# Reordered projection and output schedule, earlier DMA issue across heads, and bias building in head 0 divided between GpSimd and VectorE

A Trainium2 kernel in raw Bass, reviewed for correctness before it was run.

## The reference

~~~python
import numpy as np
import jax
import jax.numpy as jnp
def _softmax(x, axis=-1):
    return jax.nn.softmax(x, axis=axis)
def _gelu(x):
    return jax.nn.gelu(x, approximate=True)
def _silu(x):
    return jax.nn.silu(x)
def _sigmoid(x):
    return jax.nn.sigmoid(x)
def _layernorm(x, axis=-1, eps=1e-05):
    m = jnp.mean(x, axis=axis, keepdims=True)
    v = jnp.var(x, axis=axis, keepdims=True)
    return (x - m) / jnp.sqrt(v + eps)
def _scatter_add(tgt, idx, src, axis=0):
    return tgt.at[idx].add(src)
def _segment_sum(src, seg, n):
    return jax.ops.segment_sum(src, seg, n)
kernel_name = 'mk_adj_resnorm_d1_adj_r2_0a16bd'
def setup_inputs(seed: int=0):
    np.random.seed(seed)
    _w = jnp.asarray
    def _rec_inputs():
        import jax
        import jax.numpy as jnp
        _gk = jax.random.key(seed)
        x = -0.000929 + 1 * jax.random.normal(jax.random.fold_in(_gk, 1), (2048, 256), jnp.float32)
        _w = (1.0 + jnp.arange(2048, dtype=jnp.float32)) ** (-0.5)
        _w = _w / _w.mean()
        _pij = jnp.clip(0.000976562 * _w[:, None] * _w[None, :], 0.0, 1.0)
        _a = jax.random.uniform(jax.random.fold_in(_gk, 2), (2048, 2048)) < _pij
        _af = _a.astype(jnp.float32)
        _af = _af * jax.random.uniform(jax.random.fold_in(_gk, 3), (2048, 2048), jnp.float32, 0.05, 5.22011)
        adj = _af
        return (x, adj)
    x, adj = _rec_inputs()
    def _L0_gnn_setup():
        import jax, jax.numpy as jnp
        import numpy as np
        N = 1024
        HID = 256
        H = 8
        key = jax.random.key(seed)
        ks = jax.random.split(key, 8)
        x = jax.random.normal(ks[0], (N, HID), dtype=jnp.float32)
        sp = jax.random.normal(ks[1], (N, N), dtype=jnp.float32)
        zero_mask = jax.random.uniform(ks[2], (N, N)) < 0.2
        spatial_encoding = jnp.where(zero_mask, 0.0, sp)
        edge_encoding = jax.random.normal(ks[3], (N, N), dtype=jnp.float32)
        s = 1.0 / np.sqrt(HID)
        Wq = jax.random.normal(ks[4], (HID, HID * H), dtype=jnp.float32) * s
        Wk = jax.random.normal(ks[5], (HID, HID * H), dtype=jnp.float32) * s
        Wv = jax.random.normal(ks[6], (HID, HID * H), dtype=jnp.float32) * s
        Wout = jax.random.normal(ks[7], (HID * H, HID), dtype=jnp.float32) * (1.0 / np.sqrt(HID * H))
        return {'x': x, 'spatial_encoding': spatial_encoding, 'edge_encoding': edge_encoding, 'Wq': Wq, 'Wk': Wk, 'Wv': Wv, 'Wout': Wout}
    _L0_gnn_all = _L0_gnn_setup()
    _L0_gnn_in = {k: v for k, v in _L0_gnn_all.items() if k in ('Wq', 'Wk', 'Wv', 'Wout')}
    del _L0_gnn_all
    return {'x': x, 'adj': adj, 'L0_gnn_Wq': _L0_gnn_in['Wq'], 'L0_gnn_Wk': _L0_gnn_in['Wk'], 'L0_gnn_Wv': _L0_gnn_in['Wv'], 'L0_gnn_Wout': _L0_gnn_in['Wout']}
def reference(x, adj, L0_gnn_Wq, L0_gnn_Wk, L0_gnn_Wv, L0_gnn_Wout):
    import jax
    import jax.numpy as jnp
    def _L0_gnn_ref(x, spatial_encoding, edge_encoding, Wq, Wk, Wv, Wout):
        import jax, jax.numpy as jnp
        import numpy as np
        N = 1024
        HID = 256
        H = 8
        n, d = x.shape
        h = Wq.shape[1] // d
        scale = d ** (-0.5)
        q = (x @ Wq).reshape(h, n, d)
        k = (x @ Wk).reshape(h, n, d)
        v = (x @ Wv).reshape(h, n, d)
        a = jnp.einsum('hnd,hmd->hnm', q, k) * scale
        a = a + spatial_encoding + edge_encoding
        mask = spatial_encoding == 0.0
        a = jnp.where(mask, -1000000.0, a)
        a = jax.nn.softmax(a, axis=-1)
        a = jnp.where(mask, 0.0, a)
        out = jnp.einsum('hnm,hmd->hnd', a, v)
        out = out.transpose(1, 0, 2).reshape(n, h * d)
        return out @ Wout
    x = _layernorm(x + _L0_gnn_ref(x, adj, adj, L0_gnn_Wq, L0_gnn_Wk, L0_gnn_Wv, L0_gnn_Wout), axis=-1)
    return x
_drawn_inputs = setup_inputs
def setup_inputs(seed=0):
    import zlib
    import numpy as np
    out = dict(_drawn_inputs(seed))
    spreads = {}
    factors = {}
    for name, (base, spread) in spreads.items():
        noise = np.random.default_rng([zlib.crc32(name.encode()), seed]).standard_normal(out[name].shape)
        drawn = base * np.exp(spread * noise) if base else spread * noise
        out[name] = jnp.asarray(drawn.astype(out[name].dtype))
    for name, factor in factors.items():
        out[name] = (out[name] * factor).astype(out[name].dtype)
    return out
~~~

## The kernel before

This version passed the check below.

~~~python
from contextlib import ExitStack
import numpy as np
import concourse.bass as bass
from concourse import mybir
ALU = mybir.AluOpType
ACT = mybir.ActivationFunctionType
AX = mybir.AxisListType
F32 = mybir.dt.float32
F32R = mybir.dt.float32r
P = 128
HIDDEN = 256
HEADS = 8
N = 2048
ROWS = N // HEADS
BLOCKS = N // ROWS
KC = HIDDEN // P
TILES = N // P
GROUP = 4
GROUPS = TILES // GROUP
GN = GROUP * P
BANK = 512
CHUNKS = N // BANK
HALF = N // 2
HJ = HALF // BLOCKS
EPS = 1e-5
MASKED = -1.0e6
BIG = -(2.0 ** 100)
NONE = -1.0e38
Q_SCALE = HIDDEN ** -0.5 / 2
UNITS = ([("v", c) for c in range(BLOCKS)] + [("q", c) for c in range(2, BLOCKS)]
         + [("k", c) for c in range(BLOCKS)] + [("q", c) for c in range(2)])
NU = len(UNITS)
AHEAD = list(range(NU - BLOCKS - 2, NU))
RING = 6
RAW = 3
SPLIT = 2
BIAS = 4
PT = 3
MASKS = 2
def schedule():
    steps = []
    for g in range(GROUPS):
        units = iter(range(BLOCKS))
        for i in range(GROUP):
            for m in range(CHUNKS):
                steps.append(("score", g, i, m))
                if g == 0 and m % 2:
                    steps.append(("unit", next(units)))
        if g == 0:
            steps.append(("wout",))
        if g < GROUPS - 1:
            steps += [("unit", BLOCKS + 2 * g), ("unit", BLOCKS + 2 * g + 1)]
        else:
            steps += [("x", kc) for kc in range(KC)]
        if g:
            steps += [("out", g - 1, b) for b in range(2)]
        ahead = iter(AHEAD if g == GROUPS - 1 else [])
        steps += [("turn", g, j) for j in range(PT - 1)]
        for j in range(TILES):
            if j + PT - 1 < TILES:
                steps.append(("turn", g, j + PT - 1))
            steps.append(("weigh", g, j))
            if j % 2 and j < TILES:
                steps += [("unit", k) for k in [next(ahead, None)] if k is not None]
        steps += [("unit", k) for k in ahead]
    return steps + [("out", GROUPS - 1, b) for b in range(2)]
HEAD = schedule()
START = [("x", kc) for kc in range(KC)] + [("unit", k) for k in AHEAD]
HANDED = ("score", "unit", "x", "out", "turn")
HALVED = ("unit", "x", "turn")
def numbers(steps, kinds):
    return {s: n for n, s in enumerate([s for s in steps if s[0] in kinds])}
BANK_NO, START_BANK_NO = numbers(HEAD, HANDED), numbers(START, HANDED)
HI_NO, START_HI_NO = numbers(HEAD, HALVED), numbers(START, HALVED)
BANKS, START_BANKS = len(BANK_NO), len(START_BANK_NO)
HIS, START_HIS = len(HI_NO), len(START_HI_NO)
START_UNITS = len(AHEAD)
assert BANKS % RING == 0 and START_BANKS % RING == 0 and NU % RAW == 0 and NU % SPLIT == 0
def build(nc, x, adj, wq, wk, wv, wout, out):
    adj_rows = adj.rearrange("(s p c) m -> c s p m", p=P, c=BLOCKS)
    x_rows = x.rearrange("(s p c) d -> c p s d", p=P, c=BLOCKS)
    out_rows = out.rearrange("(s p c) d -> c p s d", p=P, c=BLOCKS)
    weights = {"q": wq, "k": wk, "v": wv}
    bias_kept = nc.dram_tensor("bias_kept", (TILES, P, N), F32, kind="Internal").ap()
    with ExitStack() as ctx:
        def sb(name, shape, dt=F32):
            return ctx.enter_context(nc.sbuf_tensor(name, shape, dt))
        def sem(name):
            return ctx.enter_context(nc.semaphore(name))
        kt = sb("kt", [P, 2, KC, N], F32R)
        vv = sb("vv", [P, 2, TILES, HIDDEN], F32R)
        qt = sb("qt", [P, 2, KC, GN], F32R)
        xt = sb("xt", [P, 2, KC, ROWS], F32R)
        pt = sb("pt", [P, PT, 2, GN], F32R)
        ot = sb("ot", [P, 2, KC, GN], F32R)
        w_split = sb("w_split", [P, SPLIT, 2, KC, HIDDEN], F32R)
        wout_split = sb("wout_split", [P, 2, KC, HIDDEN], F32R)
        w_raw = sb("w_raw", [P, RAW, KC, HIDDEN])
        wout_raw = sb("wout_raw", [P, KC, HIDDEN])
        x_raw = sb("x_raw", [P, ROWS // P, HIDDEN])
        bias = sb("bias", [P, BIAS, N])
        mask = sb("mask", [P, MASKS, HALF])
        probs = sb("probs", [P, GROUP, N])
        y = sb("y", [P, TILES, HIDDEN])
        ident = sb("ident", [P, P])
        maxima = sb("maxima", [P, CHUNKS])
        top = sb("top", [P, 1])
        shift = sb("shift", [P, GROUP])
        masked_sum = sb("masked_sum", [P, TILES, 2])
        unmasked = sb("unmasked", [P, 1])
        floor = sb("floor", [P, TILES])
        masked = sb("masked", [P, TILES])
        exp_sum = sb("exp_sum", [P, GROUP])
        masked_arg = sb("masked_arg", [P, GROUP])
        masked_exp = sb("masked_exp", [P, GROUP])
        masked_part = sb("masked_part", [P, GROUP])
        denom = sb("denom", [P, GROUP])
        inv_denom = sb("inv_denom", [P, GROUP])
        stats = sb("stats", [P, TILES, 6])
        moments = sb("moments", [P, TILES, 2])
        var_eps = sb("var_eps", [P, TILES])
        std = sb("std", [P, TILES])
        inv_std = sb("inv_std", [P, TILES])
        ring = ctx.enter_context(nc.psum_tensor("ring", [P, RING, BANK], F32))
        ot_acc = ctx.enter_context(nc.psum_tensor("ot_acc", [P, KC, BANK], F32))
        y_loaded = sem("y_loaded")
        x_loaded = sem("x_loaded")
        wout_loaded = sem("wout_loaded")
        wout_hi_ready = sem("wout_hi_ready")
        wout_ready = sem("wout_ready")
        w_loaded = [sem(f"w_loaded{s}") for s in range(RAW)]
        w_hi_ready = sem("w_hi_ready")
        w_ready = sem("w_ready")
        adj_loaded = [sem(f"adj_loaded{s}") for s in range(4)]
        mask_ready = sem("mask_ready")
        mask_counted = sem("mask_counted")
        bias_ready = sem("bias_ready")
        bias_stored = [sem(f"bias_stored{s}") for s in range(2)]
        bias_loaded = [sem(f"bias_loaded{s}") for s in range(BIAS)]
        bias_used = sem("bias_used")
        ident_ready = sem("ident_ready")
        bank_full = sem("bank_full")
        bank_free = sem("bank_free")
        hi_ready = sem("hi_ready")
        shift_ready = sem("shift_ready")
        exp_ready = sem("exp_ready")
        masked_arg_ready = sem("masked_arg_ready")
        masked_exp_ready = sem("masked_exp_ready")
        ot_full = sem("ot_full")
        ot_hi_ready = sem("ot_hi_ready")
        ot_ready = sem("ot_ready")
        step = sem("step")
        first_step = sem("first_step")
        pool_step = sem("pool_step")
        dve_gate = sem("dve_gate")
        var_ready = sem("var_ready")
        std_ready = sem("std_ready")
        out_ready = sem("out_ready")
        stored = sem("stored")
        def bank_no(h, s):
            return START_BANK_NO[s] + 1 if h is None else h * BANKS + (START_BANKS + BANK_NO[s] + 1)
        def hi_no(h, s):
            return START_HI_NO[s] + 1 if h is None else h * HIS + (START_HIS + HI_NO[s] + 1)
        def unit_no(h, k):
            return AHEAD.index(k) + 1 if h is None else h * NU + (START_UNITS + k + 1)
        def unit_slot(h, k, slots):
            return (AHEAD.index(k) if h is None else START_UNITS + k) % slots
        def unit_loads(h, k):
            n = AHEAD.index(k) if h is None else START_UNITS + k
            return (n // RAW + 1) * 16 if h is None else h * (NU // RAW * 16) + (n // RAW + 1) * 16
        def bank_of(h, s):
            return ring[:, (START_BANK_NO if h is None else BANK_NO)[s] % RING, :]
        def two(ap):
            return ap.rearrange("p (a b) -> p a b", a=2)
        def split_of(h, s):
            if s[0] == "x":
                return [xt[:, part, s[1], :] for part in range(2)], bank_of(h, s)[:, 0:ROWS], 1.0
            if s[0] == "turn":
                return [pt[:, s[2] % PT, part, :] for part in range(2)], bank_of(h, s), 1.0
            kind, c = UNITS[s[1]]
            if kind == "k":
                dst = [kt[:, part, :, c * ROWS:(c + 1) * ROWS] for part in range(2)]
            elif kind == "v":
                dst = [vv[:, part, 2 * c:2 * c + 2, :] for part in range(2)]
            else:
                dst = [qt[:, part, :, c % 2 * ROWS:(c % 2 + 1) * ROWS] for part in range(2)]
            return dst, two(bank_of(h, s)), Q_SCALE if kind == "q" else 1.0
        def tile_ends(s):
            return s[0] == "score" and s[3] == CHUNKS - 1
        def bias_slot(first, t):
            return bias[:, t % 2 if first else t % BIAS, :]
        def adj_slot(k):
            return bias[:, 2 + k % 4 // 2, k % 2 * HALF:(k % 2 + 1) * HALF]
        block = ctx.enter_context(nc.Block())
        @block.sync
        def _(sp):
            def load_x(first_row):
                sp.dma_start(x_raw[:, :, :], x[bass.ds(first_row, ROWS), :].rearrange(
                    "(s p) d -> p s d", p=P)).then_inc(x_loaded, 16)
            def load_unit(h, k):
                kind, c = UNITS[k]
                sp.wait_ge(w_ready, unit_no(h, k))
                sp.dma_start(w_raw[:, unit_slot(h, k, RAW), :, :], weights[kind].rearrange(
                    "(k p) n -> p k n", p=P)[:, :, c * HIDDEN:(c + 1) * HIDDEN]
                             ).then_inc(w_loaded[unit_slot(h, k, RAW)], 16)
            def load_adj(k):
                if k >= 4:
                    sp.wait_ge(bias_ready, k - 3)
                sp.dma_start(adj_slot(k), adj_rows[k // 4, k // 2 % 2, :, k % 2 * HALF:(k % 2 + 1) * HALF]
                             ).then_inc(adj_loaded[k % 4], 16)
            def store_bias(t):
                sp.wait_ge(bias_ready, 2 * t + 2)
                sp.dma_start(bias_kept[t], bias_slot(True, t)).then_inc(bias_stored[t % 2], 16)
            def load_bias(h, t):
                sp.wait_ge(bias_used, h * TILES + t + 1)
                sp.dma_start(bias_slot(False, t), bias_kept[t]).then_inc(bias_loaded[t % BIAS], 16)
            def head(h, first):
                if not first:
                    for t in range(BIAS):
                        load_bias(h, t)
                sp.wait_ge(bank_full, h * BANKS + START_BANKS)
                load_x(((h + 1) % HEADS) * ROWS)
                sp.wait_ge(wout_ready, h + 1)
                sp.dma_start(wout_raw[:, :, :], wout[bass.ds(h * HIDDEN, HIDDEN), :].rearrange(
                    "(k p) n -> p k n", p=P)).then_inc(wout_loaded, 16)
                for k in range(RAW + SPLIT):
                    load_unit(h, k)
                for s in HEAD:
                    if s[0] == "unit" and s[1] + RAW + SPLIT < NU:
                        load_unit(h, s[1] + RAW + SPLIT)
                    if tile_ends(s):
                        t = GROUP * s[1] + s[2]
                        if first:
                            store_bias(t)
                            if t + 2 < TILES:
                                load_adj(2 * t + 4)
                                load_adj(2 * t + 5)
                        elif t + BIAS < TILES:
                            load_bias(h, t + BIAS)
            load_x(0)
            for n, k in enumerate(AHEAD):
                load_unit(None, k)
                if n in (2, 3, 4, 5):
                    load_adj(n - 2)
            for c in range(BLOCKS):
                sp.dma_start(y[:, 2 * c:2 * c + 2, :], x_rows[c]).then_inc(y_loaded, 16)
            head(0, True)
            for s in range(2):
                sp.wait_ge(bias_stored[s], 16 * (TILES // 2))
            sp.wait_ge(bias_used, BIAS + TILES)
            with sp.Fori(1, HEADS) as h:
                head(h, False)
            for c in range(BLOCKS):
                sp.wait_ge(out_ready, c + 1)
                sp.dma_start(out_rows[c], y[:, 2 * c:2 * c + 2, :]).then_inc(stored, 16)
            sp.wait_ge(stored, 16 * BLOCKS)
        @block.gpsimd
        def _(pool):
            def lo_unit(h, k):
                s, r = unit_slot(h, k, SPLIT), unit_slot(h, k, RAW)
                pool.wait_ge(w_hi_ready, unit_no(h, k))
                nc.gpsimd.tensor_tensor(w_split[:, s, 1, :, :], w_raw[:, r, :, :],
                                        w_split[:, s, 0, :, :].bitcast(F32), ALU.subtract).then_inc(w_ready, 1)
            def add_bias(t):
                for k in (2 * t, 2 * t + 1):
                    pool.wait_ge(mask_counted, k + 1)
                    if t >= 2 and k % 2 == 0:
                        pool.wait_ge(bias_used, BIAS + t - 1)
                        pool.wait_ge(bias_stored[t % 2], 16 * (t // 2))
                    dst = bias_slot(True, t).rearrange("p (c i) -> p c i", c=BLOCKS)
                    nc.gpsimd.tensor_tensor(
                        dst[:, :, k % 2 * HJ:(k % 2 + 1) * HJ],
                        adj_slot(k).rearrange("p (i c) -> p c i", c=BLOCKS),
                        mask[:, k % MASKS, :].rearrange("p (i c) -> p c i", c=BLOCKS),
                        ALU.add).then_inc(bias_ready, 1)
            def head(h, first):
                for k in range(SPLIT):
                    lo_unit(h, k)
                for s in HEAD:
                    if s[0] == "unit" and s[1] + SPLIT < NU:
                        lo_unit(h, s[1] + SPLIT)
                    elif s[0] == "wout":
                        pool.wait_ge(wout_hi_ready, h + 1)
                        nc.gpsimd.tensor_tensor(wout_split[:, 1, :, :], wout_raw[:, :, :],
                                                wout_split[:, 0, :, :].bitcast(F32), ALU.subtract
                                                ).then_inc(wout_ready, 1)
                    elif first and tile_ends(s) and GROUP * s[1] + s[2] + 2 < TILES:
                        add_bias(GROUP * s[1] + s[2] + 2)
            nc.gpsimd.memset(ident[:, :], 0.0).then_inc(pool_step, 1)
            pool.wait_ge(pool_step, 1)
            nc.gpsimd.affine_select(out=ident[:, :], in_=ident[:, :], compare_op=ALU.not_equal, fill=1.0, base=0,
                                    pattern=[[-1, P]], channel_multiplier=1).then_inc(ident_ready, 1)
            pool.sem_inc(w_ready, RAW)
            pool.sem_inc(wout_ready, 1)
            for n, k in enumerate(AHEAD):
                lo_unit(None, k)
                if n in (4, 8):
                    add_bias(n // 4 - 1)
            head(0, True)
            with pool.Fori(1, HEADS) as h:
                head(h, False)
        @block.scalar
        def _(act):
            def hi_unit(h, k):
                s, r = unit_slot(h, k, SPLIT), unit_slot(h, k, RAW)
                act.wait_ge(w_loaded[r], unit_loads(h, k))
                nc.scalar.activation(w_split[:, s, 0, :, :], w_raw[:, r, :, :], ACT.Copy).then_inc(w_hi_ready, 1)
            def hi_part(h, s):
                dst, src, factor = split_of(h, s)
                act.wait_ge(bank_full, bank_no(h, s))
                nc.scalar.activation(dst[0], src, ACT.Copy, scale=factor).then_inc(hi_ready, 1)
            def count(t):
                for k in (2 * t, 2 * t + 1):
                    act.wait_ge(mask_ready, k + 1)
                    nc.scalar.activation(mask[:, k % MASKS, :], mask[:, k % MASKS, :], ACT.Copy,
                                         accum_out=masked_sum[:, t, k % 2:k % 2 + 1]).then_inc(mask_counted, 1)
            def head(h, first):
                for k in range(SPLIT):
                    hi_unit(h, k)
                for s in HEAD:
                    if s[0] in HALVED:
                        hi_part(h, s)
                    if s[0] == "unit" and s[1] + SPLIT < NU:
                        hi_unit(h, s[1] + SPLIT)
                    elif s[0] == "wout":
                        act.wait_ge(wout_loaded, h * 16 + 16)
                        nc.scalar.activation(wout_split[:, 0, :, :], wout_raw[:, :, :], ACT.Copy
                                             ).then_inc(wout_hi_ready, 1)
                    elif tile_ends(s):
                        g, i = s[1], s[2]
                        t = GROUP * g + i
                        if first and t + 2 < TILES:
                            count(t + 2)
                        act.wait_ge(shift_ready, h * TILES + t + 1)
                        nc.scalar.activation(probs[:, i, :], probs[:, i, :], ACT.Exp, bias=shift[:, i:i + 1],
                                             scale=2.0, accum_out=exp_sum[:, i:i + 1]).then_inc(exp_ready, 1)
                        if i == GROUP - 1:
                            act.wait_ge(masked_arg_ready, h * GROUPS + g + 1)
                            nc.scalar.activation(masked_exp[:, :], masked_arg[:, :], ACT.Exp
                                                 ).then_inc(masked_exp_ready, 1)
                    elif s[0] == "weigh" and s[2] == TILES - 1:
                        for dc in range(KC):
                            act.wait_ge(ot_full, h * (GROUPS * KC) + s[1] * KC + dc + 1)
                            nc.scalar.activation(ot[:, 0, dc, :], ot_acc[:, dc, :], ACT.Copy
                                                 ).then_inc(ot_hi_ready, 1)
            for k in AHEAD[:SPLIT]:
                hi_unit(None, k)
            for n, s in enumerate(START):
                hi_part(None, s)
                if s[0] == "unit" and s[1] + SPLIT < NU:
                    hi_unit(None, s[1] + SPLIT)
                if n in (3, 6):
                    count(n // 3 - 1)
            head(0, True)
            with act.Fori(1, HEADS) as h:
                head(h, False)
            act.wait_ge(var_ready, 1)
            nc.scalar.activation(std[:, :], var_eps[:, :], ACT.Sqrt).then_inc(std_ready, 1)
        @block.tensor
        def _(pe):
            def product(dst, lhs, rhs, first, last):
                nc.tensor.matmul(dst, lhs(1), rhs(0), start=first, stop=False)
                nc.tensor.matmul(dst, lhs(0), rhs(1), start=False, stop=False)
                return nc.tensor.matmul(dst, lhs(0), rhs(0), start=False, stop=last)
            def turn_x(bank, kc):
                for n in range(ROWS // P):
                    last = nc.tensor.transpose(bank[:, n * P:(n + 1) * P], x_raw[:, n, kc * P:(kc + 1) * P],
                                               ident[:, :])
                return last
            def project(h, bank, k):
                pe.wait_ge(w_ready, unit_no(h, k) + RAW)
                w = w_split[:, unit_slot(h, k, SPLIT)]
                for b in range(2):
                    cut = slice(b * P, (b + 1) * P)
                    for kc in range(KC):
                        def of_x(part, cols=slice(0, ROWS)):
                            return xt[:, part, kc, cols]
                        def of_w(part, cols=slice(0, HIDDEN)):
                            return w[:, part, kc, cols]
                        if UNITS[k][0] == "v":
                            last = product(two(bank)[:, b, :], lambda n: of_x(n, cut), of_w, kc == 0, kc == KC - 1)
                        else:
                            last = product(two(bank)[:, b, :], lambda n: of_w(n, cut), of_x, kc == 0, kc == KC - 1)
                return last
            def score(h, first, bank, g, i, m):
                if i == m == 0:
                    if g:
                        pe.wait_ge(bank_free, bank_no(h, ("unit", BLOCKS + 2 * g - 1)) + RING)
                    else:
                        pe.wait_ge(bank_free, h * BANKS + (START_BANKS + RING - (0 if first else 2)))
                for dc in range(KC):
                    last = product(bank, lambda n: qt[:, n, dc, i * P:(i + 1) * P],
                                   lambda n: kt[:, n, dc, m * BANK:(m + 1) * BANK], dc == 0, dc == KC - 1)
                return last
            def out_product(h, bank, g, b):
                if b == 0:
                    pe.wait_ge(ot_ready, h * (GROUPS * KC) + (g + 1) * KC)
                    pe.wait_ge(wout_ready, h + 2)
                for n in range(2):
                    cut = slice((2 * b + n) * P, (2 * b + n + 1) * P)
                    for dc in range(KC):
                        last = product(two(bank)[:, n, :], lambda part: ot[:, part, dc, cut],
                                       lambda part: wout_split[:, part, dc, :], dc == 0, dc == KC - 1)
                return last
            def turn_probs(h, bank, g, j):
                for i in range(GROUP):
                    if j == 0:
                        pe.wait_ge(exp_ready, h * TILES + GROUP * g + i + 1)
                    last = nc.tensor.transpose(bank[:, i * P:(i + 1) * P], probs[:, i, j * P:(j + 1) * P],
                                               ident[:, :])
                return last
            def weigh(h, g, j):
                pe.wait_ge(bank_free, bank_no(h, ("turn", g, j)) + RING)
                for dc in range(KC):
                    last = product(ot_acc[:, dc, :], lambda n: vv[:, n, j, dc * P:(dc + 1) * P],
                                   lambda n: pt[:, j % PT, n, :], j == 0, j == TILES - 1)
                    if j == TILES - 1:
                        last.then_inc(ot_full, 1)
            def run(h, steps, first=True):
                for s in steps:
                    if s[0] in HANDED:
                        bank = bank_of(h, s)
                        pe.wait_ge(bank_free, bank_no(h, s))
                    if s[0] == "x":
                        if s[1] == 0:
                            pe.wait_ge(x_loaded, 16 if h is None else h * 16 + 32)
                        turn_x(bank, s[1]).then_inc(bank_full, 1)
                    elif s[0] == "unit":
                        if s[1] == AHEAD[0]:
                            pe.wait_ge(bank_free, bank_no(h, ("x", KC - 1)) + RING)
                        project(h, bank, s[1]).then_inc(bank_full, 1)
                    elif s[0] == "score":
                        score(h, first, bank, *s[1:]).then_inc(bank_full, 1)
                    elif s[0] == "out":
                        out_product(h, bank, *s[1:]).then_inc(bank_full, 1)
                    elif s[0] == "turn":
                        turn_probs(h, bank, *s[1:]).then_inc(bank_full, 1)
                    elif s[0] == "weigh":
                        weigh(h, *s[1:])
            pe.wait_ge(ident_ready, 1)
            run(None, START)
            run(0, HEAD)
            with pe.Fori(1, HEADS) as h:
                run(h, HEAD, False)
        @block.vector
        def _(dve):
            GROUP_STEPS = 3
            STEPS = GROUPS * GROUP_STEPS
            made = [0]
            def own(ins):
                made[0] += 1
                ins.then_inc(first_step, 1)
                dve.wait_ge(first_step, made[0])
            def lo_part(h, s):
                dst, src, factor = split_of(h, s)
                dve.wait_ge(hi_ready, hi_no(h, s))
                nc.vector.scalar_tensor_tensor(out=dst[1], in0=src, scalar=factor, in1=dst[0].bitcast(F32),
                                               op0=ALU.mult, op1=ALU.subtract).then_inc(bank_free, 1)
            def write_masks(t):
                for k in (2 * t, 2 * t + 1):
                    dve.wait_ge(adj_loaded[k % 4], (k // 4 + 1) * 16)
                    if k >= MASKS:
                        dve.wait_ge(bias_ready, k - MASKS + 1)
                    nc.vector.tensor_scalar(mask[:, k % MASKS, :], adj_slot(k), 0.0, BIG, ALU.is_equal, ALU.mult
                                            ).then_inc(mask_ready, 1)
            def find_floor(t):
                dve.wait_ge(mask_counted, 2 * t + 2)
                own(nc.vector.tensor_scalar(unmasked[:, :], masked_sum[:, t, 0:1], masked_sum[:, t, 1:2], 0.0,
                                            ALU.add, ALU.is_equal))
                own(nc.vector.tensor_scalar(floor[:, t:t + 1], unmasked[:, :], NONE, MASKED / 2, ALU.mult, ALU.min))
            def bias_scores(h, first, s):
                g, i, m = s[1:]
                t = GROUP * g + i
                if m == 0:
                    if first:
                        find_floor(t)
                        dve.wait_ge(bias_ready, 2 * t + 2)
                    else:
                        dve.wait_ge(bias_loaded[t % BIAS], h * (TILES // BIAS * 16)
                                    + (t // BIAS + 1 - TILES // BIAS) * 16)
                dve.wait_ge(bank_full, bank_no(h, s))
                dve.sem_inc(dve_gate, 1)
                cut = slice(m * BANK, (m + 1) * BANK)
                nc.vector.tensor_tensor_reduce(probs[:, i, cut], bank_of(h, s), bias_slot(first, t)[:, cut],
                                               1.0, floor[:, t:t + 1], ALU.add, ALU.max, maxima[:, m:m + 1]
                                               ).then_inc(bank_free, 1)
                if m < CHUNKS - 1:
                    return
                dve.wait_ge(bank_free, bank_no(h, s) + RING)
                nc.vector.tensor_reduce(top[:, :], maxima[:, :], AX.X, ALU.max).then_inc(bias_used, 1)
                dve.wait_ge(bias_used, h * TILES + (t + 1 + BIAS))
                nc.vector.tensor_scalar(shift[:, i:i + 1], top[:, :], -2.0, None, ALU.mult).then_inc(shift_ready, 1)
                if first and t + 2 < TILES:
                    write_masks(t + 2)
                if i == GROUP - 1:
                    dve.wait_ge(shift_ready, h * TILES + GROUP * (g + 1))
                    nc.vector.tensor_scalar(masked_arg[:, :], shift[:, :], MASKED, 0.0, ALU.add, ALU.min
                                            ).then_inc(masked_arg_ready, 1)
            def invert_denominators(h, first, g):
                tiles = slice(GROUP * g, GROUP * (g + 1))
                if first:
                    own(nc.vector.tensor_tensor(masked[:, tiles], masked_sum[:, tiles, 0], masked_sum[:, tiles, 1],
                                                ALU.add))
                    own(nc.vector.tensor_scalar(masked[:, tiles], masked[:, tiles], 1.0 / BIG, None, ALU.mult))
                dve.wait_ge(masked_exp_ready, h * GROUPS + g + 1)
                nc.vector.tensor_tensor(masked_part[:, :], masked[:, tiles], masked_exp[:, :], ALU.mult
                                        ).then_inc(step, 1)
                dve.wait_ge(step, h * STEPS + g * GROUP_STEPS + 1)
                dve.wait_ge(exp_ready, h * TILES + GROUP * (g + 1))
                nc.vector.tensor_tensor(denom[:, :], masked_part[:, :], exp_sum[:, :], ALU.add).then_inc(step, 1)
                dve.wait_ge(step, h * STEPS + g * GROUP_STEPS + 2)
                nc.vector.reciprocal(inv_denom[:, :], denom[:, :]).then_inc(step, 1)
            def add_output(h, s):
                g, b = s[1:]
                dve.wait_ge(step, h * STEPS + (g + 1) * GROUP_STEPS)
                dve.wait_ge(bank_full, bank_no(h, s))
                for n in range(2):
                    i = 2 * b + n
                    rows = y[:, GROUP * g + i, :]
                    last = nc.vector.scalar_tensor_tensor(
                        out=rows, in0=two(bank_of(h, s))[:, n, :], scalar=inv_denom[:, i:i + 1], in1=rows,
                        op0=ALU.mult, op1=ALU.add)
                last.then_inc(bank_free, 1)
            def split_output(h, g):
                for dc in range(KC):
                    dve.wait_ge(ot_hi_ready, h * (GROUPS * KC) + g * KC + dc + 1)
                    nc.vector.scalar_tensor_tensor(out=ot[:, 1, dc, :], in0=ot_acc[:, dc, :], scalar=1.0,
                                                   in1=ot[:, 0, dc, :].bitcast(F32), op0=ALU.mult,
                                                   op1=ALU.subtract).then_inc(ot_ready, 1)
            def head(h, first):
                for s in HEAD:
                    if s[0] in HALVED:
                        lo_part(h, s)
                    elif s[0] == "score":
                        bias_scores(h, first, s)
                    elif s[0] == "out":
                        add_output(h, s)
                    elif s[0] == "weigh" and s[2] == TILES - 1:
                        invert_denominators(h, first, s[1])
                        split_output(h, s[1])
            dve.sem_inc(bank_free, RING)
            dve.sem_inc(bias_used, BIAS)
            for n, s in enumerate(START):
                lo_part(None, s)
                if n in (2, 5):
                    write_masks(n // 3)
            dve.wait_ge(y_loaded, 16 * BLOCKS)
            head(0, True)
            with dve.Fori(1, HEADS) as h:
                head(h, False)
            done = HEADS * STEPS
            dve.wait_ge(bank_free, HEADS * BANKS + START_BANKS + RING)
            for t in range(TILES):
                nc.vector.bn_stats(stats[:, t, :], y[:, t, :]).then_inc(step, 1)
            for t in range(TILES):
                dve.wait_ge(step, done + t + 1)
                nc.vector.bn_aggr(moments[:, t, :], stats[:, t, :]).then_inc(step, 1)
            dve.wait_ge(step, done + 2 * TILES)
            nc.vector.tensor_scalar(var_eps[:, :], moments[:, :, 1], EPS, None, ALU.add).then_inc(var_ready, 1)
            dve.wait_ge(std_ready, 1)
            nc.vector.reciprocal(inv_std[:, :], std[:, :]).then_inc(step, 1)
            dve.wait_ge(step, done + 2 * TILES + 1)
            for t in range(TILES):
                last = nc.vector.tensor_scalar(y[:, t, :], y[:, t, :], moments[:, t, 0:1], inv_std[:, t:t + 1],
                                               ALU.subtract, ALU.mult)
                if t % 2:
                    last.then_inc(out_ready, 1)
def kernel(x, adj, L0_gnn_Wq, L0_gnn_Wk, L0_gnn_Wv, L0_gnn_Wout):
    import concourse.bacc as bacc
    from concourse.bass_utils import run_bass_kernel_spmd
    nc = bacc.Bacc("TRN2", target_bir_lowering=False, num_devices=1)
    arrays = {"x": x, "adj": adj, "wq": L0_gnn_Wq, "wk": L0_gnn_Wk, "wv": L0_gnn_Wv, "wout": L0_gnn_Wout}
    arrays = {name: np.ascontiguousarray(a) for name, a in arrays.items()}
    aps = [nc.dram_tensor(name, a.shape, mybir.dt.from_np(a.dtype), kind="ExternalInput").ap()
           for name, a in arrays.items()]
    out = nc.dram_tensor("out", (N, HIDDEN), F32, kind="ExternalOutput").ap()
    build(nc, *aps, out)
    return run_bass_kernel_spmd(nc, [arrays], core_ids=[0]).results[0]["out"]
~~~

## The change

The change spreads the projection units over each head so that TensorE always has independent work while softmax results are pending. V units 6 and 7 and the output products are interleaved with the first transposes, and the next head's x is turned after group 2. The sync engine issues the next head's bias and weight loads during the tail of the current head. In head 0 the adjacency bias halves are made by both GpSimd and VectorE, each with its own ready semaphore.

~~~diff
--- before.py
+++ after.py
@@ -26,10 +26,10 @@
 MASKED = -1.0e6
 BIG = -(2.0 ** 100)
 NONE = -1.0e38
 Q_SCALE = HIDDEN ** -0.5 / 2
-UNITS = ([("v", c) for c in range(BLOCKS)] + [("q", c) for c in range(2, BLOCKS)]
-         + [("k", c) for c in range(BLOCKS)] + [("q", c) for c in range(2)])
+UNITS = ([("v", c) for c in range(6)] + [("q", 2), ("q", 3)] + [("v", c) for c in range(6, BLOCKS)]
+         + [("q", c) for c in range(4, BLOCKS)] + [("k", c) for c in range(BLOCKS)] + [("q", 0), ("q", 1)])
 NU = len(UNITS)
 AHEAD = list(range(NU - BLOCKS - 2, NU))
 RING = 6
 RAW = 3
@@ -37,34 +37,30 @@
 BIAS = 4
 PT = 3
 MASKS = 2
 def schedule():
+    units = iter(range(NU))
+    def unit():
+        return ("unit", next(units))
     steps = []
     for g in range(GROUPS):
-        units = iter(range(BLOCKS))
         for i in range(GROUP):
             for m in range(CHUNKS):
                 steps.append(("score", g, i, m))
-                if g == 0 and m % 2:
-                    steps.append(("unit", next(units)))
-        if g == 0:
-            steps.append(("wout",))
-        if g < GROUPS - 1:
-            steps += [("unit", BLOCKS + 2 * g), ("unit", BLOCKS + 2 * g + 1)]
-        else:
+                if g == 0 and m % 2 and (i, m) < (GROUP - 1, 0):
+                    steps.append(unit())
+        steps += [("wout",)] if g == 0 else []
+        steps += [unit(), unit()]
+        steps += [("out", g - 1, 0) if g else unit(), ("turn", g, 0)]
+        steps += [("out", g - 1, 1) if g else unit(), ("turn", g, 1)]
+        for j in range(TILES):
+            steps += [("turn", g, j + PT - 1)] if j + PT - 1 < TILES else []
+            steps.append(("weigh", g, j))
+            if g == GROUPS - 1 and j % 2 and j < 12:
+                steps.append(unit())
+        if g == GROUPS - 2:
             steps += [("x", kc) for kc in range(KC)]
-        if g:
-            steps += [("out", g - 1, b) for b in range(2)]
-        ahead = iter(AHEAD if g == GROUPS - 1 else [])
-        steps += [("turn", g, j) for j in range(PT - 1)]
-        for j in range(TILES):
-            if j + PT - 1 < TILES:
-                steps.append(("turn", g, j + PT - 1))
-            steps.append(("weigh", g, j))
-            if j % 2 and j < TILES:
-                steps += [("unit", k) for k in [next(ahead, None)] if k is not None]
-        steps += [("unit", k) for k in ahead]
-    return steps + [("out", GROUPS - 1, b) for b in range(2)]
+    return steps + [("unit", k) for k in units] + [("out", GROUPS - 1, b) for b in range(2)]
 HEAD = schedule()
 START = [("x", kc) for kc in range(KC)] + [("unit", k) for k in AHEAD]
 HANDED = ("score", "unit", "x", "out", "turn")
 HALVED = ("unit", "x", "turn")
@@ -133,9 +129,9 @@
         w_ready = sem("w_ready")
         adj_loaded = [sem(f"adj_loaded{s}") for s in range(4)]
         mask_ready = sem("mask_ready")
         mask_counted = sem("mask_counted")
-        bias_ready = sem("bias_ready")
+        bias_ready = {"pool": sem("bias_ready_pool"), "dve": sem("bias_ready_dve")}
         bias_stored = [sem(f"bias_stored{s}") for s in range(2)]
         bias_loaded = [sem(f"bias_loaded{s}") for s in range(BIAS)]
         bias_used = sem("bias_used")
         ident_ready = sem("ident_ready")
@@ -190,8 +186,24 @@
         def bias_slot(first, t):
             return bias[:, t % 2 if first else t % BIAS, :]
         def adj_slot(k):
             return bias[:, 2 + k % 4 // 2, k % 2 * HALF:(k % 2 + 1) * HALF]
+        def maker(k):
+            return "dve" if k % 2 or k < 4 else "pool"
+        def wait_for_bias(eng, k, own=None):
+            if maker(k) != own:
+                eng.wait_ge(bias_ready[maker(k)], sum(maker(n) == maker(k) for n in range(k + 1)))
+        def add_bias(eng, k):
+            t = k // 2
+            eng.wait_ge(mask_counted, k + 1)
+            if t >= 2:
+                eng.wait_ge(bias_used, BIAS + t - 1)
+                eng.wait_ge(bias_stored[t % 2], 16 * (t // 2))
+            dst = bias_slot(True, t).rearrange("p (c i) -> p c i", c=BLOCKS)
+            eng.tensor_tensor(dst[:, :, k % 2 * HJ:(k % 2 + 1) * HJ],
+                              adj_slot(k).rearrange("p (i c) -> p c i", c=BLOCKS),
+                              mask[:, k % MASKS, :].rearrange("p (i c) -> p c i", c=BLOCKS),
+                              ALU.add).then_inc(bias_ready[maker(k)], 1)
         block = ctx.enter_context(nc.Block())
         @block.sync
         def _(sp):
             def load_x(first_row):
@@ -204,53 +216,66 @@
                     "(k p) n -> p k n", p=P)[:, :, c * HIDDEN:(c + 1) * HIDDEN]
                              ).then_inc(w_loaded[unit_slot(h, k, RAW)], 16)
             def load_adj(k):
                 if k >= 4:
-                    sp.wait_ge(bias_ready, k - 3)
+                    wait_for_bias(sp, k - 4)
                 sp.dma_start(adj_slot(k), adj_rows[k // 4, k // 2 % 2, :, k % 2 * HALF:(k % 2 + 1) * HALF]
                              ).then_inc(adj_loaded[k % 4], 16)
             def store_bias(t):
-                sp.wait_ge(bias_ready, 2 * t + 2)
+                for k in (2 * t, 2 * t + 1):
+                    wait_for_bias(sp, k)
                 sp.dma_start(bias_kept[t], bias_slot(True, t)).then_inc(bias_stored[t % 2], 16)
             def load_bias(h, t):
                 sp.wait_ge(bias_used, h * TILES + t + 1)
                 sp.dma_start(bias_slot(False, t), bias_kept[t]).then_inc(bias_loaded[t % BIAS], 16)
-            def head(h, first):
-                if not first:
-                    for t in range(BIAS):
-                        load_bias(h, t)
+            def begin(h):
                 sp.wait_ge(bank_full, h * BANKS + START_BANKS)
                 load_x(((h + 1) % HEADS) * ROWS)
                 sp.wait_ge(wout_ready, h + 1)
                 sp.dma_start(wout_raw[:, :, :], wout[bass.ds(h * HIDDEN, HIDDEN), :].rearrange(
                     "(k p) n -> p k n", p=P)).then_inc(wout_loaded, 16)
-                for k in range(RAW + SPLIT):
-                    load_unit(h, k)
-                for s in HEAD:
-                    if s[0] == "unit" and s[1] + RAW + SPLIT < NU:
-                        load_unit(h, s[1] + RAW + SPLIT)
-                    if tile_ends(s):
-                        t = GROUP * s[1] + s[2]
-                        if first:
-                            store_bias(t)
-                            if t + 2 < TILES:
-                                load_adj(2 * t + 4)
-                                load_adj(2 * t + 5)
-                        elif t + BIAS < TILES:
-                            load_bias(h, t + BIAS)
+            def feed(h, s, first=False):
+                if s[0] == "unit" and s[1] + RAW + SPLIT < NU:
+                    load_unit(h, s[1] + RAW + SPLIT)
+                if tile_ends(s):
+                    t = GROUP * s[1] + s[2]
+                    if first:
+                        store_bias(t)
+                        if t + 2 < TILES:
+                            load_adj(2 * t + 4)
+                            load_adj(2 * t + 5)
+                    elif t + BIAS < TILES:
+                        load_bias(h, t + BIAS)
+            last_scores = HEAD.index(("score", GROUPS - 1, GROUP - 1, CHUNKS - 1))
+            before, behind = HEAD[:last_scores + 1], HEAD[last_scores + 1:]
             load_x(0)
             for n, k in enumerate(AHEAD):
                 load_unit(None, k)
-                if n in (2, 3, 4, 5):
-                    load_adj(n - 2)
+                if n in (1, 2, 3, 4):
+                    load_adj(n - 1)
             for c in range(BLOCKS):
                 sp.dma_start(y[:, 2 * c:2 * c + 2, :], x_rows[c]).then_inc(y_loaded, 16)
-            head(0, True)
+            for k in range(RAW + SPLIT):
+                load_unit(0, k)
+            begin(0)
+            for s in before:
+                feed(0, s, True)
             for s in range(2):
                 sp.wait_ge(bias_stored[s], 16 * (TILES // 2))
             sp.wait_ge(bias_used, BIAS + TILES)
             with sp.Fori(1, HEADS) as h:
-                head(h, False)
+                coming = iter(range(BIAS))
+                for s in behind:
+                    feed(h - 1, s)
+                    if s[0] == "turn" and s[2] < BIAS:
+                        load_bias(h, next(coming))
+                for k in range(RAW + SPLIT):
+                    load_unit(h, k)
+                begin(h)
+                for s in before:
+                    feed(h, s)
+            for s in behind:
+                feed(HEADS - 1, s)
             for c in range(BLOCKS):
                 sp.wait_ge(out_ready, c + 1)
                 sp.dma_start(out_rows[c], y[:, 2 * c:2 * c + 2, :]).then_inc(stored, 16)
             sp.wait_ge(stored, 16 * BLOCKS)
@@ -260,20 +285,8 @@
                 s, r = unit_slot(h, k, SPLIT), unit_slot(h, k, RAW)
                 pool.wait_ge(w_hi_ready, unit_no(h, k))
                 nc.gpsimd.tensor_tensor(w_split[:, s, 1, :, :], w_raw[:, r, :, :],
                                         w_split[:, s, 0, :, :].bitcast(F32), ALU.subtract).then_inc(w_ready, 1)
-            def add_bias(t):
-                for k in (2 * t, 2 * t + 1):
-                    pool.wait_ge(mask_counted, k + 1)
-                    if t >= 2 and k % 2 == 0:
-                        pool.wait_ge(bias_used, BIAS + t - 1)
-                        pool.wait_ge(bias_stored[t % 2], 16 * (t // 2))
-                    dst = bias_slot(True, t).rearrange("p (c i) -> p c i", c=BLOCKS)
-                    nc.gpsimd.tensor_tensor(
-                        dst[:, :, k % 2 * HJ:(k % 2 + 1) * HJ],
-                        adj_slot(k).rearrange("p (i c) -> p c i", c=BLOCKS),
-                        mask[:, k % MASKS, :].rearrange("p (i c) -> p c i", c=BLOCKS),
-                        ALU.add).then_inc(bias_ready, 1)
             def head(h, first):
                 for k in range(SPLIT):
                     lo_unit(h, k)
                 for s in HEAD:
@@ -284,19 +297,17 @@
                         nc.gpsimd.tensor_tensor(wout_split[:, 1, :, :], wout_raw[:, :, :],
                                                 wout_split[:, 0, :, :].bitcast(F32), ALU.subtract
                                                 ).then_inc(wout_ready, 1)
                     elif first and tile_ends(s) and GROUP * s[1] + s[2] + 2 < TILES:
-                        add_bias(GROUP * s[1] + s[2] + 2)
+                        add_bias(nc.gpsimd, 2 * (GROUP * s[1] + s[2]) + 4)
             nc.gpsimd.memset(ident[:, :], 0.0).then_inc(pool_step, 1)
             pool.wait_ge(pool_step, 1)
             nc.gpsimd.affine_select(out=ident[:, :], in_=ident[:, :], compare_op=ALU.not_equal, fill=1.0, base=0,
                                     pattern=[[-1, P]], channel_multiplier=1).then_inc(ident_ready, 1)
             pool.sem_inc(w_ready, RAW)
             pool.sem_inc(wout_ready, 1)
-            for n, k in enumerate(AHEAD):
+            for k in AHEAD:
                 lo_unit(None, k)
-                if n in (4, 8):
-                    add_bias(n // 4 - 1)
             head(0, True)
             with pool.Fori(1, HEADS) as h:
                 head(h, False)
         @block.scalar
@@ -348,9 +359,9 @@
             for n, s in enumerate(START):
                 hi_part(None, s)
                 if s[0] == "unit" and s[1] + SPLIT < NU:
                     hi_unit(None, s[1] + SPLIT)
-                if n in (3, 6):
+                if n in (4, 7):
                     count(n // 3 - 1)
             head(0, True)
             with act.Fori(1, HEADS) as h:
                 head(h, False)
@@ -384,9 +395,9 @@
                 return last
             def score(h, first, bank, g, i, m):
                 if i == m == 0:
                     if g:
-                        pe.wait_ge(bank_free, bank_no(h, ("unit", BLOCKS + 2 * g - 1)) + RING)
+                        pe.wait_ge(bank_free, bank_no(h, ("unit", UNITS.index(("q", 2 * g + 1)))) + RING)
                     else:
                         pe.wait_ge(bank_free, h * BANKS + (START_BANKS + RING - (0 if first else 2)))
                 for dc in range(KC):
                     last = product(bank, lambda n: qt[:, n, dc, i * P:(i + 1) * P],
@@ -459,9 +470,9 @@
             def write_masks(t):
                 for k in (2 * t, 2 * t + 1):
                     dve.wait_ge(adj_loaded[k % 4], (k // 4 + 1) * 16)
                     if k >= MASKS:
-                        dve.wait_ge(bias_ready, k - MASKS + 1)
+                        wait_for_bias(dve, k - MASKS, "dve")
                     nc.vector.tensor_scalar(mask[:, k % MASKS, :], adj_slot(k), 0.0, BIG, ALU.is_equal, ALU.mult
                                             ).then_inc(mask_ready, 1)
             def find_floor(t):
                 dve.wait_ge(mask_counted, 2 * t + 2)
@@ -473,9 +484,10 @@
                 t = GROUP * g + i
                 if m == 0:
                     if first:
                         find_floor(t)
-                        dve.wait_ge(bias_ready, 2 * t + 2)
+                        for k in (2 * t, 2 * t + 1):
+                            wait_for_bias(dve, k)
                     else:
                         dve.wait_ge(bias_loaded[t % BIAS], h * (TILES // BIAS * 16)
                                     + (t // BIAS + 1 - TILES // BIAS) * 16)
                 dve.wait_ge(bank_full, bank_no(h, s))
@@ -483,8 +495,10 @@
                 cut = slice(m * BANK, (m + 1) * BANK)
                 nc.vector.tensor_tensor_reduce(probs[:, i, cut], bank_of(h, s), bias_slot(first, t)[:, cut],
                                                1.0, floor[:, t:t + 1], ALU.add, ALU.max, maxima[:, m:m + 1]
                                                ).then_inc(bank_free, 1)
+                if first and m == 1 and 2 <= t + 1 < TILES:
+                    add_bias(nc.vector, 2 * t + 3)
                 if m < CHUNKS - 1:
                     return
                 dve.wait_ge(bank_free, bank_no(h, s) + RING)
                 nc.vector.tensor_reduce(top[:, :], maxima[:, :], AX.X, ALU.max).then_inc(bias_used, 1)
@@ -541,10 +555,13 @@
             dve.sem_inc(bank_free, RING)
             dve.sem_inc(bias_used, BIAS)
             for n, s in enumerate(START):
                 lo_part(None, s)
-                if n in (2, 5):
-                    write_masks(n // 3)
+                if n in (3, 6):
+                    write_masks(n // 3 - 1)
+                if n in (5, 8):
+                    for k in (0, 1):
+                        add_bias(nc.vector, n // 3 * 2 - 2 + k)
             dve.wait_ge(y_loaded, 16 * BLOCKS)
             head(0, True)
             with dve.Fori(1, HEADS) as h:
                 head(h, False)
~~~

## The check

The check is the build for the chip, then a run in the instruction-level simulator with its race detector on. The run must end, and the outputs must be finite and agree with the reference within bounds. The ways it can end:

A. it passes
B. a data race: two accesses to the same memory (SBUF, PSUM or DRAM) that nothing orders, a PSUM bank conflict among them
C. a semaphore race: a wait that different increments can meet, or an increment or clear that is not ordered with a wait and can change what the wait sees
D. deadlock or hang: instructions wait on each other for ever, whether the build finds the cycle, the simulator stops, or the run times out
E. NaN or inf turns up in an output or on the way
F. wrong values: finite, but they differ from the reference by more than the check allows
G. a read of memory that was never written or still holds another tile's data, or an access out of bounds
H. the build refuses the kernel: no space, an operand or instruction that the hardware rules do not allow, or a check of the builder such as low-precision accumulation
I. the chip stops the program with an error

## The review, before the run

**Unit order.** `units` yields 0..23 strictly in order. Group 0 takes 6 + 2 + 2, groups 1 and 2 take 2 each, group 3 takes 2 + 6, and 2 remain, for a total of 24. Handed steps are 64 scores + 24 units + 2 x + 8 out + 64 turns = 162, and 162 % 6 = 0. Slot parity for `RAW` and `SPLIT` is therefore unchanged.

**qt and kt.** Q2/Q3 are units 6 and 7, after every group 0 score. `UNITS.index(("q", 2 * g + 1))` gives 7, 11 and 13, each before its group. K units 14 onward come after the last score. ScalarE writes kt only after `bank_full` for that unit, so PE order protects the old kt. The `- 2` in the first score wait still matches, because two `out` steps follow unit 23.

**vv.** V6 and V7 are units 8 and 9. Weigh 12 to 15 wait for the free counts of later turns, so both parts are written by then.

**xt.** The x steps follow unit 13, the last unit using the current rows. Unit 14 waits `bank_no(h, ("x", KC - 1)) + RING`. `x_raw` is loaded in `begin(h)`, after every step of the previous head.

**pt, ot, ot_acc, inv_denom.** Turn j+2 still follows weigh j-1. `weigh(g, 0)` waits for the lo part of turn 0, which VectorE issues after `split_output(g-1)`. Both outs of g-1 precede the next write of `ot` and `inv_denom`.

**Bias makers.** VectorE makes k = 0..3 and odd 5..31. Pool makes even 4..30. All 32 halves are made once. Each semaphore has one incrementing engine, and the count in `wait_for_bias` matches issue order. VectorE waits even for its own halves before reading bias, so the same-engine read-after-write is covered.

**Bias slot reuse.** For tile t, `bias_used >= BIAS + t - 1` means tile t-2 was consumed. `bias_stored[t % 2] >= 16 * (t // 2)` means its store landed. Both makers now wait for both. Pool and VectorE may write one slot at once, but their columns are disjoint: [256c, 256c+128) and [256c+128, 256c+256). The old `out_rows` stores already interleave unordered DMAs in DRAM, so exact overlap appears to be what is checked.

**Mask reuse.** Even halves made by Pool are awaited. VectorE halves skip the wait through `own`. In the start phase, `add_bias` 0 and 1 at n=5 read both masks and `write_masks(1)` at n=6 overwrites them. That is write-after-read on one in-order engine, the least trusted place. ScalarE's in-place write is covered by the `mask_counted` wait inside `add_bias`.

**Adjacency slots.** `load_adj(k)` waits for bias half k-4. That half's maker waited on `mask_counted`, hence on the mask read as well.

**Cycles in head 0.** At tile 1, m=1, VectorE's `add_bias` for k=5 needs `mask_counted >= 6`, tile 0 consumed and store 0 done. ScalarE's `count(2)` and the sync engine's store both sit at the end of tile 0. Pool's k=4 needs the same tile's end and precedes `lo_unit` 3. `write_masks(t+2)` needs Pool half 2t+2, issued at the end of tile t-1. Every wait points backward in the common order, and the start phase also resolves.

**Sync loop.** `before` holds units 0..13 and so loads through 18. `behind` loads 19..23. It contains exactly four turns with `s[2] < BIAS`, so `coming` is consumed once each. `load_bias(h, 0)` waits `h*16 + 1`, meaning tile 12 of the previous head is done, which is slot 0's last user in every head but head 0. Before the loop, both store semaphores reach 128 and `bias_used` reaches 20. `load_unit(h, 4)` needs only lo of unit 1, which does not depend on `begin(h)`. The last head's tail is fed after the loop.

**Build and numerics.** `h - 1` is ordinary loop-value arithmetic. The VectorE add uses fp32 operands, all starting at partition 0, and one addend is always zero. No buffer grows, and one semaphore is added.

Chances: A 85%, B 7%, C 1%, D 3%, E 0.5%, F 1.5%, G 0.5%, H 1%, I 0.5%.

Forecast: A.

## The result

The version failed with a data race.

~~~text
RaceCondition: Single-core race (core 0)
WRITE(mask) without proper synchronization with prior op READ(mask) which is DVE instruction #9, but this WRITE is only synchronized with DVE instructions through #6.
Prior Instruction I-5650 : DVE TensorTensor wait:S[mask_counted]>=1 out=[dt.float32@bias_set:[[8192, 128], [256, 8], [1, 128]]] in=[dt.float32@bias_set+4096:[[8192, 128], [1, 8], [8, 128]], dt.float32@mask_set:[[2048, 128], [1, 8], [8, 128]]] op=AluOpType.add  update:S[bias_ready_dve]++1
Current Instruction I-5656 : DVE TensorScalarPtr wait:S[adj_loaded2]>=16 out=[dt.float32@mask_set:[[2048, 128], [1, 1024]]] in=[dt.float32@bias_set+6144:[[8192, 128], [1, 1024]], 0, -1267650600228229400000000000000] op0=AluOpType.is_equal reverse0=False op1=AluOpType.mult reverse1=False apply_transpose=False is_tensor_scalar_addr=False is_scalar_tensor_tensor=False is_tensor_tensor_scan=False negate_second_output=False  update:S[mask_ready]++1
~~~

## The repair

A later version passed the same check. Against the failing version:

~~~diff
--- before.py
+++ after.py
@@ -189,9 +189,8 @@
             return bias[:, 2 + k % 4 // 2, k % 2 * HALF:(k % 2 + 1) * HALF]
         def maker(k):
             return "dve" if k % 2 or k < 4 else "pool"
-        def wait_for_bias(eng, k, own=None):
-            if maker(k) != own:
-                eng.wait_ge(bias_ready[maker(k)], sum(maker(n) == maker(k) for n in range(k + 1)))
+        def wait_for_bias(eng, k):
+            eng.wait_ge(bias_ready[maker(k)], sum(maker(n) == maker(k) for n in range(k + 1)))
         def add_bias(eng, k):
             t = k // 2
             eng.wait_ge(mask_counted, k + 1)
@@ -471,7 +470,7 @@
                 for k in (2 * t, 2 * t + 1):
                     dve.wait_ge(adj_loaded[k % 4], (k // 4 + 1) * 16)
                     if k >= MASKS:
-                        wait_for_bias(dve, k - MASKS, "dve")
+                        wait_for_bias(dve, k - MASKS)
                     nc.vector.tensor_scalar(mask[:, k % MASKS, :], adj_slot(k), 0.0, BIG, ALU.is_equal, ALU.mult
                                             ).then_inc(mask_ready, 1)
             def find_floor(t):
~~~

## Which parts matter

Each of these was run through the same check:

- only the part of the repair at lines 474 to 474 (from `wait_for_bias(dve, k - MASKS, "dve")`) of the failing version: passed the check

## Why

**The fault.** The half-mask for k occupies `mask[:, k % MASKS, :]` with `MASKS = 2`, so the write for k=2 reuses the slot that bias half 0 reads. Before the change GpSimd read that slot. `write_masks` waited for it with `dve.wait_ge(bias_ready, k - MASKS + 1)`.

The change gives halves 0 to 3 and every odd half to VectorE through `"dve" if k % 2 or k < 4 else "pool"`. It replaces the wait with `wait_for_bias(dve, k - MASKS, "dve")`. Inside, `if maker(k) != own:` drops the wait whenever VectorE made the half. Reader and next writer are then on one engine, and in the start phase only program order stands between them.

**The order of events.** VectorE's instructions in the start phase, leaving out waits and `sem_inc`, count as follows:

- #1 to #4: `lo_part` for n=0 to 3.
- #5, #6: `write_masks(0)`, the masks k=0 and k=1.
- #7, #8: `lo_part` for n=4 and 5.
- #9, #10: `add_bias` for k=0 and k=1.
- #11: `lo_part` for n=6.
- #12, #13: `write_masks(1)`, the masks k=2 and k=3.

The message fits this count. The prior TensorTensor waits `mask_counted` >= 1, which is `k + 1` for k=0. It reads `bias_set+4096`, which is `adj_slot(0)`. The current instruction waits `adj_loaded2` and reads `bias_set+6144`, which is `adj_slot(2)`. Both touch the start of `mask`.

"Through #6" also follows. `add_bias` for k=1 waits `mask_counted` >= 2. ScalarE raises that after waiting `mask_ready` >= 2, which #6 makes. The other waits VectorE passes before #12 lead back to VectorE work no later than #6. `load_adj(2)` waits for no bias half. The `hi_ready` wait at n=6 goes through PE, whose `bank_free` waits reach back only to the first `lo_part` steps. So #12 writes the slot with nothing showing that #9 has finished.

The same gap lies between #10 and #13. The run stopped before it could report that one.

**Later tiles.** After `add_bias(nc.vector, 2 * t + 3)` at m=1, VectorE passes `dve.wait_ge(bank_free, bank_no(h, s) + RING)` at the last chunk. It then waits on `bias_used` for its own `tensor_reduce`. Both wait for VectorE instructions issued after that add. The masks of halves 2 and 3, read at n=8, are next written after the same two waits of tile 0. By the "through #" form of the message they should cover the skipped wait, so only the start phase appears exposed. No run isolates this.

**The repair.** The part run decides: line 474 alone, `wait_for_bias(dve, k - MASKS)`, passes. With `own` left at `None`, the test is always true. VectorE then waits `bias_ready_dve` >= 1 before k=2 and >= 2 before k=3.

This is a cure, not a silencing: the write starts only after the reading instruction has completed. It cannot deadlock, because both adds come earlier in VectorE's own stream and do not depend on the later write.

Removing the `own` parameter and the `if` is tidying, since this was the only call that passed it. The new step order and the sync engine's earlier loads have no part in the report. The split of the adds put the reader on VectorE, but it needed no change besides the wait. All three stay in the version that passes.

**Not settled.** No run shows whether waits for k=2 and k=3 alone would be enough.

## On a chip

Harm on a chip is not shown. The Trainium skill's page "VectorE: DVE Perf Modes" measures stale data for a same-engine read-after-write with no semaphore and says one intervening VectorE instruction removes it; it measures no write-after-read, and here two instructions lie between each reader and its overwriting writer. A completion wait is still an ordering that the code itself states.

## The review in hindsight

The review found the exact place: "`add_bias` 0 and 1 at n=5 read both masks and `write_masks(1)` at n=6 overwrites them." The next sentence names the doubt rightly: "That is write-after-read on one in-order engine, the least trusted place." What went wrong is that the forecast then let issue order stand as ordering, and left B at 7% without closing the suspicion by a line of code.

The code spoke against that assumption. VectorE waits on itself elsewhere: `own` waits after each instruction, and `top` and `maxima` are overwritten only after VectorE has passed `bank_free` or `bias_used` waits on the reader itself or on later work of its own. Counting the start phase from #1 to #12 would then have shown that the newest VectorE work known complete at the mask write was #6, while the reader was #9.

The argument offered under bias slot reuse, that two DMAs interleave in DRAM, concerned another buffer and did not bear on this one. The other closures, on step counts, semaphore makers, slot reuse and the sync loop, are in keeping with the repaired version passing with those parts unchanged.

## What to carry to other kernels

When work moves from one engine to another so that a buffer's reader and next writer share an engine, keep the wait on the reader's completion: this race detector rejected a write-after-read that only program order covered. For each such reuse on a compute engine, count the engine's instructions and find the newest one that a wait or an explicit drain proves complete; it must be at or past the last reader. DMAs do not complete in issue order, so this count does not serve for them. Check prologues separately, because self-waits in the steady loop may cover a gap that the start phase leaves open.
